# A change to a kernel

A Trainium2 kernel in raw Bass. Each change is traced through the code before it is run; then its result is given, and at the end why.

## The inputs

From the reference program:

~~~python
kernel_name = 'mk_gnn_resnorm_d4_gnn_r64_39b743'
~~~

The reference program's inputs, by name, type and shape:

~~~text
x: float32 [50000, 128]
src: int32 [25000]
dst: int32 [25000]
edge_weight: float32 [25000]
edge_weight1: float32 [25000, 1]
L0_gnn_W_edge: float32 [257, 128]
L0_gnn_b_edge: float32 [128]
L0_gnn_W_node: float32 [256, 128]
L0_gnn_b_node: float32 [128]
L1_gnn_q_w0: float32 [128, 128]
L1_gnn_q_b0: float32 [128]
L1_gnn_k_w0: float32 [128, 128]
L1_gnn_k_b0: float32 [128]
L1_gnn_v_w0: float32 [128, 128]
L1_gnn_v_b0: float32 [128]
L1_gnn_s_w0: float32 [128, 128]
L1_gnn_s_b0: float32 [128]
L1_gnn_q_w1: float32 [128, 128]
L1_gnn_q_b1: float32 [128]
L1_gnn_k_w1: float32 [128, 128]
L1_gnn_k_b1: float32 [128]
L1_gnn_v_w1: float32 [128, 128]
L1_gnn_v_b1: float32 [128]
L1_gnn_s_w1: float32 [128, 128]
L1_gnn_s_b1: float32 [128]
L2_gnn_W_l: float32 [128, 128]
L2_gnn_b_l: float32 [128]
L2_gnn_W_r: float32 [128, 128]
L2_gnn_b_r: float32 [128]
L2_gnn_W_e: float32 [1, 128]
L2_gnn_att: float32 [4, 32]
L2_gnn_bias: float32 [128]
L2_gnn_ln_w: float32 [128]
L2_gnn_ln_b: float32 [128]
L3_gnn_W: float32 [128, 128]
~~~

## The kernel

This version passes the check below. Parts that the changes do not touch are left out, as marked.

~~~python
from contextlib import ExitStack
import concourse.bass as bass
from concourse import mybir
from concourse.alu_op_type import AluOpType as ALU
F32 = mybir.dt.float32
BF16 = mybir.dt.bfloat16
I32 = mybir.dt.int32
U8 = mybir.dt.uint8
ACT = mybir.ActivationFunctionType
AX_X = mybir.AxisListType.X
P = 128
NODES, EDGES = 50000, 25000
TILE = 512
STEPS = 49
# ... lines 15 to 17 left out
COLS = EDGE_ROWS // P
HALF = COLS // 2
FAR = float(2 ** 100)
# ... lines 21 to 35 left out
class Step:
    def __init__(self, i, c):
        self.i, self.c = i, c
    def tile(self, lag):
        t = Tile(self.i, self.c - lag)
        return None if isinstance(t.n, int) and not 0 <= t.n < STEPS else t
    def group(self, lag):
        g = Tile(self.i, self.c - lag)
        if isinstance(g.n, int) and not 0 <= g.n <= STEPS:
            return None, 0, 0
        return g, (0 if self.tile(lag) else 2), (3 if self.tile(lag + 1) else 2)
def run_steps(lag, step):
    for c in range(STEPS + lag):
        step(Step(0, c))
def tiles_in_slot(s, slots=2):
    return (STEPS + slots - 1 - s) // slots
def wait(eng, sem, value):
    if not (isinstance(value, int) and value <= 0):
        eng.wait_ge(sem, value)
# ... lines 55 to 72 left out
def setup(nc, io, h):
    with ExitStack() as ctx:
        ctx.enter_context(nc.cleanup_on_exit())
        sem = lambda name: nc.alloc_semaphore("i_" + name)
# ... lines 77 to 80 left out
        here, prior = sb("here", [HALF, 2 * P], I32), sb("prior", [HALF, 2 * P], I32)
        goes_here, far_here = sb("goes_here", [HALF, 2 * P], U8), sb("far_here", [HALF, 2 * P], BF16)
        ew1, ewsum = sb("ew1", [P, COLS]), sb("ewsum", [P, 1])
# ... lines 84 to 119 left out
        def _(sp):
# ... lines 121 to 134 left out
            for n in range(STEPS):
                if n == src_slots:
                    sp.wait_ge(masks_stored, 32)
                    sp.dma_start(h.cont[:, :], h.cont_flat.to_broadcast([P, EDGE_ROWS])).then_inc(conts_landed, 16)
# ... lines 139 to 159 left out
        def _(dve):
            links = [0]
            def link(ins):
                links[0] += 1
                ins.then_inc(chain, 1)
                dve.wait_ge(chain, links[0])
            nc.vector.memset(h.w_edge_row[:, :], 0.0)
            nc.vector.memset(h.w_e_row[:, :], 0.0).then_inc(rows_zero, 1)
# ... lines 168 to 184 left out
            nc.vector.tensor_scalar(far_here[:, :], goes_here[:, :], -1.0, FAR, ALU.add, ALU.mult).then_inc(masks_ready, 1)
# ... lines 186 to 226 left out
            nc.vector.tensor_reduce(ewsum[:, :], ew1[:, :], AX_X, ALU.add).then_inc(sum_ready, 1)
            dve.wait_ge(place_ready, STEPS)
# ... lines 229 to 262 left out
            link(nc.vector.scalar_tensor_tensor(out=h.b_self[:, :], in0=rowm[:, 0:1], scalar=h.col("w_e"),
                                                in1=h.blr[:, :], op0=ALU.mult, op1=ALU.add))
# ... lines 265 to 334 left out
        def _(pool):
# ... lines 336 to 339 left out
            for k in range(4 * (EARLY_TILES + ROW_SLOTS)):
                wait(pool, hit_ready, k - 4 * (EARLY_TILES + ROW_SLOTS) + STEPS)
# ... lines 342 to 359 left out
def free_of_stores(eng, t, g, a, b, node_stored, edge_stored):
    if a == 0:
        wait(eng, node_stored[g.slot], 16 * g.half)
    if b == 3:
        e = Tile(g.i, g.c - 1)
        wait(eng, edge_stored[e.slot], 16 * e.half)
def store_group(sp, g, a, b, t, table, xo, out_ready, node_stored, edge_stored):
# ... lines 367 to 369 left out
    if a == 0:
        sp.dma_start(node_rows(table, g.n), xo[:, g.slot, 0:2, :]).then_inc(node_stored[g.slot], 16)
    if b == 3:
        e = Tile(g.i, g.c - 1)
        sp.dma_start(edge_rows(table, e.n), by_row(xo[:, g.slot, 2, :])).then_inc(edge_stored[e.slot], 16)
def all_stored(sp, node_stored, edge_stored):
    for s in range(2):
        sp.wait_ge(node_stored[s], 16 * tiles_in_slot(s))
        sp.wait_ge(edge_stored[s], 16 * tiles_in_slot(s))
# ... lines 379 to 383 left out
def dst_rows_by(n):
    early = 4 * EARLY_TILES
    return min(4 * STEPS, early + -(-(4 * STEPS - early) * n // (STEPS - ROW_SLOTS)))
# ... lines 387 to 391 left out
def layer0(nc, io, h):
    with ExitStack() as ctx:
        ctx.enter_context(nc.cleanup_on_exit())
        sem = lambda name: nc.alloc_semaphore("e_" + name)
        sb = lambda name, shape, dt=F32: ctx.enter_context(nc.sbuf_tensor(name, shape, dt))
        ps = lambda name, banks: ctx.enter_context(nc.psum_tensor(name, [P, banks, TILE], F32))
        x0, x1 = io["x0"], io["x1"]
        edge_slots, cen_slots = 3, 3
        edgeT = sb("edgeT", [P, edge_slots, 2, TILE])
        xn, nodeT = sb("xn", [P, 2, 2, TILE]), sb("nodeT", [P, 2, 2, TILE])
        erow = sb("erow", [P, 2, TILE])
# ... lines 403 to 407 left out
        psT, psZ, psY, psE = ps("psT", 2), ps("psZ", 1), ps("psY", 3), ps("psE", 2)
        node_landed, erow_landed, node_stored, edge_stored, xb_stored = [
            [sem(f"{n}{s}") for s in range(2)] for n in (
                "node_landed", "erow_landed", "node_stored", "edge_stored", "xb_stored")]
        (e_turned, n_turned, e_kept, n_kept, erow_zero, z_ready, z01_ready, msg_ready, red_ready, yn_ready, ye_ready,
         y01_ready, lr_ready, te_ready, tn_ready, ee_ready, en_ready, ce_ready, cn_ready, sq_ready, var_ready,
         lnv_ready, rstd_ready, out_ready, xb_ready, masked, last_landed) = map(sem, (
             "e_turned", "n_turned", "e_kept", "n_kept", "erow_zero", "z_ready", "z01_ready", "msg_ready", "red_ready",
# ... lines 416 to 420 left out
        def _(pool):
            def step(t):
                n = t.tile(0).n
                pool.wait_ge(e_turned, n + 1)
                soon = n + ROW_SLOTS
                if soon < STEPS:
                    pool.wait_ge(h.xs0_landed[soon % ROW_SLOTS], 64 * (soon // ROW_SLOTS))
                    for j in range(4):
                        gather_src(pool, io, h, 4 * soon + j)
                for k in range(dst_rows_by(n), dst_rows_by(n + 1)):
                    pool.wait_ge(h.xd0_landed[k // 4 % EARLY_TILES], 64 * (k // 4 // EARLY_TILES))
                    gather_dst(pool, io, h, k)
            run_steps(0, step)
        @block.sync
        def _(sp):
# ... lines 436 to 439 left out
            def step(t):
                now, (g, a, b) = t.tile(0), t.group(4)
                if now:
                    s = now.slot
                    wait(sp, n_turned, now.n - 1)
                    sp.dma_start(xn[:, s, :, :], node_rows(x0, now.n)).then_inc(node_landed[s], 16)
                    wait(sp, z_ready, now.n - 1)
                    sp.dma_start(erow[0:1, s, :], io["ew"][:, bass.ds(now.n * TILE, TILE)]).then_inc(erow_landed[s], 16)
                store_group(sp, g, a, b, t, x1, xo, out_ready, node_stored, edge_stored)
                if g and a == 0:
                    sp.wait_ge(xb_ready, g.n + 1)
                    sp.dma_start(node_rows(io["x1b"], g.n), xb[:, g.slot, :, :]).then_inc(xb_stored[g.slot], 16)
            run_steps(5, step)
            all_stored(sp, node_stored, edge_stored)
# ... lines 454 to 457 left out
        def _(pe):
# ... lines 459 to 473 left out
            def step(t):
                soon, now, last, old = t.tile(-1), t.tile(0), t.tile(1), t.tile(2)
                if now:
# ... lines 477 to 484 left out
                    pe.wait_ge(erow_landed[now.slot], 16 * (now.half + 1))
                    wait(pe, ce_ready, now.n - 2)
                    wait(pe, msg_ready, now.n)
                    nc.tensor.matmul(psZ[:, 0, :], h.w["w_src"][:, :], edgeT[:, e, 1, :], start=True, stop=False)
                    nc.tensor.matmul(psZ[:, 0, :], h.w["w_dst"][:, :], edgeT[:, e, 0, :], start=False, stop=False)
                    nc.tensor.matmul(psZ[:, 0, :], h.w_edge_row[:, :], erow[:, now.slot, :],
                                     start=False, stop=True).then_inc(z_ready, 1)
# ... lines 492 to 506 left out
                if old:
                    pe.wait_ge(te_ready, old.n + 1)
                    wait(pe, msg_ready, old.n + 3 if now else STEPS)
                    centred(psZ[:, 0, :], tT[:, 2, :]).then_inc(ee_ready, 1)
                if last:
                    pe.wait_ge(red_ready, last.n + 1)
                    wait(pe, lr_ready, last.n + 1)
                    nc.tensor.matmul(psY[:, 2, :], h.w["w_node"][:, :], edgeT[:, last.at(edge_slots), 0, :],
# ... lines 515 to 517 left out
            run_steps(2, step)
        @block.scalar
        def _(act):
            nc.scalar.preload_act_table_set(LN_EXP)
            def keep_edges(e):
                act.wait_ge(e_turned, e.n + 1)
                wait(act, te_ready, e.n - edge_slots + 1)
                nc.scalar.activation(edgeT[:, e.at(edge_slots), :, :], psT[:, :, :], ACT.Copy).then_inc(e_kept, 1)
            def step(t):
# ... lines 527 to 542 left out
                if now:
                    act.wait_ge(z_ready, now.n + 1)
                    wait(act, msg_ready, now.n)
                    nc.scalar.activation(z01[:, :], psZ[:, 0, :], ACT.Identity, bias=h.x01b_edge[:, :],
# ... lines 547 to 556 left out
                if old:
                    act.wait_ge(ee_ready, old.n + 1)
                    nc.scalar.activation(cen[:, g.at(cen_slots), 2, :], psZ[:, 0, :], ACT.Copy).then_inc(ce_ready, 1)
# ... lines 560 to 567 left out
            run_steps(4, step)
        @block.vector
        def _(dve):
            nc.vector.memset(erow[:, :, :], 0.0).then_inc(erow_zero, 1)
            def step(t):
                now, last, old = t.tile(0), t.tile(1), t.tile(2)
                (g, a, b), (g2, a2, b2), (g3, a3, b3) = t.group(1), t.group(2), t.group(3)
                if g:
# ... lines 576 to 578 left out
                    nc.vector.scalar_tensor_tensor(out=lr[:, a:b, :], in0=psY[:, a:b, :], scalar=h.col("b_node"),
# ... lines 580 to 585 left out
                if old:
                    wait(dve, ee_ready, old.n)
                    nc.vector.tensor_tensor(tT[:, 2, :], lr[:, 2, :], edgeT[:, old.at(edge_slots), 0, :],
                                            ALU.add).then_inc(te_ready, 1)
                if now:
# ... lines 591 to 593 left out
                    nc.vector.scalar_tensor_tensor(out=msg[:, :], in0=psZ[:, 0, :], scalar=h.col("b_edge"),
# ... lines 595 to 602 left out
                if g3:
                    dve.wait_ge(rstd_ready, g3.n + 1)
                    e = Tile(g3.i, g3.c - 1)
                    if a3 == 0:
                        wait(dve, node_stored[g3.slot], 16 * g3.half)
                    if b3 == 3:
                        wait(dve, edge_stored[e.slot], 16 * e.half)
# ... lines 610 to 613 left out
                    scale = rstd[:, g3.slot, 4 * a3:4 * b3].rearrange("p (b o) -> p b o", o=1).to_broadcast(
# ... lines 615 to 618 left out
                    if a3 == 0:
# ... lines 620 to 622 left out
                        nc.vector.tensor_tensor(wide(xb[:, g3.slot, :, :]), wide(xo[:, g3.slot, 0:2, :]),
                                                h.s_b1c[:, :].rearrange("p (o f) -> p o f", o=1).to_broadcast([P, 8, P]),
                                                ALU.add).then_inc(xb_ready, 1)
            run_steps(4, step)
# ... lines 627 to 642 left out
def conv(nc, io, h, layer):
    with ExitStack() as ctx:
        ctx.enter_context(nc.cleanup_on_exit())
        tag = f"c{layer}_"
        sem = lambda name: nc.alloc_semaphore(tag + name)
# ... lines 648 to 654 left out
        b_q, b_k, b_v = h.col(f"q_b{layer}"), h.col(f"k_b{layer}"), h.b_vs[:, layer:layer + 1]
# ... lines 656 to 661 left out
        last_rows, last_T = (sb("last_rows", [STEPS, P]), sb("last_T", [P, STEPS])) if spread else (None, None)
# ... lines 663 to 676 left out
        far_landed, src_landed, dst_landed, node_landed, x1n_landed, x1e_landed, node_stored, edge_stored = [
            [sem(f"{n}{s}") for s in range(2)] for n in
            ("far_landed", "src_landed", "dst_landed", "node_landed", "x1n_landed", "x1e_landed", "node_stored",
             "edge_stored")]
# ... lines 681 to 692 left out
        def _(pool):
# ... lines 694 to 697 left out
            def step(t):
                now = t.tile(0)
                if spread:
                    gather_rows(nc, pool, h, now, table, xs, src_landed, turned)
                else:
                    gather_pair(nc, pool, h, now, table, xs, xd, src_landed, dst_landed, turned, 4)
            run_steps(0, step)
        @block.sync
        def _(sp):
            def load_dst(e):
# ... lines 708 to 710 left out
                sp.dma_start(goes_on[:, s, 0:TILE - 1], h.cont_flat[:, here].to_broadcast([P, TILE - 1])
                             ).then_inc(on_landed[s], 16)
            def step(t):
                now, last, (g, a, b) = t.tile(0), t.tile(1), t.group(2)
                soon = t.tile(-1)
                if spread and now and isinstance(now.n, int) and now.n == 0:
                    load_dst(now)
                if spread and now and soon:
                    load_dst(soon)
                if now:
                    s = now.slot
                    wait(sp, turned, per_tile * (now.n - 1))
                    sp.dma_start(xn[:, s, :, :], node_rows(table, now.n)).then_inc(node_landed[s], 16)
                    if not layer:
                        here = bass.ds(now.n * TILE, TILE)
                        wait(sp, m_ready, now.n - 1)
                        sp.dma_start(h.far[:, here], io["far"][:, here].to_broadcast([P, TILE])
                                     ).then_inc(far_landed[s], 16)
                if layer:
                    u0 = t.group(0)[0]
                    if u0:
                        wait(sp, pren_ready, 2 * u0.n - 2)
                        sp.sem_inc(starts_sp, 1)
                        wait(sp, pree_ready, u0.n - 2)
                        sp.sem_inc(starts_sp, 1)
                    if now:
                        sp.dma_start(x1r[:, u0.slot, 0:2, :], node_rows(io["x1b"], now.n)).then_inc(x1n_landed[now.slot], 16)
                    if last:
                        sp.dma_start(by_row(x1r[:, u0.slot, 2, :]),
                                     edge_rows(io["x1"], last.n)).then_inc(x1e_landed[last.slot], 16)
                if layer:
                    store_group(sp, g, a, b, t, result, xo, out_ready, node_stored, edge_stored)
                    return
                if last:
                    sp.wait_ge(out_ready, last.n + 1)
                    sp.dma_start(node_rows(result, last.n), xo[:, last.slot, 0:2, :]).then_inc(node_stored[last.slot], 16)
                old = t.tile(3)
                if old:
                    sp.wait_ge(oute_ready, old.n + 1)
                    sp.dma_start(edge_rows(result, old.n), by_row(xe[:, old.slot, :])).then_inc(edge_stored[old.slot], 16)
            run_steps(3, step)
            all_stored(sp, node_stored, edge_stored)
        @block.tensor
        def _(pe):
# ... lines 755 to 786 left out
            def values(now):
# ... lines 788 to 793 left out
            def step_spread(t):
                now, old, soon = t.tile(0), t.tile(2), t.tile(-1)
                if now:
                    s = now.slot
                    if isinstance(now.n, int) and now.n == 0:
                        pe.wait_ge(last_landed, 16)
                        nc.tensor.transpose(psA[:, 0:STEPS], last_rows[:, :], h.w["ident"][0:STEPS, 0:STEPS]
# ... lines 801 to 808 left out
                if now:
# ... lines 810 to 818 left out
                    values(now)
                    own_rows(now, 1)
                    alike(now)
            def step(t):
                now, last = t.tile(0), t.tile(1)
                if now:
                    s = now.slot
                    turn(0, now, xs[:, s, :], src_landed[s], 64 * (now.half + 1))
                    turn(1, now, xd[:, s, :], dst_landed[s], 64 * (now.half + 1))
                    pe.wait_ge(turned_sb, 4 * now.n + 2)
                    wait(pe, kq_ready, now.n)
                    nc.tensor.matmul(psQ[:, :], w_q[:, :], xdT[:, s, :], start=True, stop=True).then_inc(q_ready, 1)
                    turn(2, now, xn[:, s, 0, :], node_landed[s], 16 * (now.half + 1))
                    turn(3, now, xn[:, s, 1, :], node_landed[s], 16 * (now.half + 1))
                    pe.wait_ge(q_sb, now.n + 1)
                    nc.tensor.matmul(psQ[:, :], w_k[:, :], xsT[:, s, :], start=True, stop=True).then_inc(k_ready, 1)
                    values(now)
                    own_rows(now, 0)
                    own_rows(now, 1)
                    alike(now)
                if last:
                    edge_products(last)
            run_steps(2 if spread else 1, step_spread if spread else step)
        @block.scalar
        def _(act):
# ... lines 844 to 848 left out
            def keep_edges(last):
                act.wait_ge(ee_ready, last.n + 1)
                wait(act, edge_stored[last.slot], 16 * last.half)
                nc.scalar.activation(xe[:, last.slot, :], psE[2][:, :], ACT.Relu).then_inc(oute_ready, 1)
            def scale_rows(t, g, a, b, first, end):
                act.wait_ge(rstd_ready, g.n + 1)
                free_of_stores(act, t, g, a, b, node_stored, edge_stored)
# ... lines 856 to 860 left out
            def step(t):
# ... lines 862 to 916 left out
                if now and not layer:
                    act.wait_ge(pren_ready, 2 * now.n + 2)
                    wait(act, node_stored[s], 16 * now.half)
                    nc.scalar.activation(xo[:, s, 0:2, :], pre[:, s, 0:2, :], ACT.Relu).then_inc(out_ready, 1)
            run_steps(2, step)
        @block.vector
        def _(dve):
# ... lines 924 to 932 left out
            if spread:
                dve.wait_ge(last_turned, 1)
                nc.vector.tensor_copy(last_T[:, :], psA[:, 0:STEPS]).then_inc(last_kept, 1)
# ... lines 936 to 947 left out
            def step(t):
                now, last, (g, a, b) = t.tile(0), t.tile(1), t.group(1)
                if last:
# ... lines 951 to 954 left out
                    if not layer:
                        dve.wait_ge(far_landed[s], 16 * (last.half + 1))
# ... lines 957 to 1007 left out
                if now and not layer:
                    wait(dve, out_ready, now.n - 1)
                    for k in range(2):
                        dve.wait_ge(en_ready, 2 * now.n + 1 + k)
                        nc.vector.tensor_tensor(by_row(pre[:, now.slot, k, :]), by_row(psE[k][:, :]),
                                                s_bias[:, :].rearrange("p (o f) -> p o f", o=1).to_broadcast([P, 4, P]),
# ... lines 1014 to 1020 left out
            run_steps(2 if layer else 1, step)
def is_tile(n):
    return 0 <= n < STEPS
def layer2(nc, io, h):
    with ExitStack() as ctx:
        ctx.enter_context(nc.cleanup_on_exit())
        sem = lambda name: nc.alloc_semaphore("g_" + name)
        sb = lambda name, shape, dt=F32: ctx.enter_context(nc.sbuf_tensor("g_" + name, shape, dt))
        ps = lambda name, banks: ctx.enter_context(nc.psum_tensor("g_" + name, [P, banks, TILE], F32))
        table = io["x2"]
        lag, ring, runs = 11, 12, 7
        heads, chunks, chunk = 4, 32, 112
        ends = lag + STEPS + 3
# ... lines 1034 to 1037 left out
        edgeT, nodeT = sb("edgeT", [P, 2, 2, TILE]), sb("nodeT", [P, 2, 2, TILE])
        xn, x2e = sb("xn", [P, 4, 2, TILE]), sb("x2e", [P, 4, TILE])
        erow = sb("erow", [P, 2, TILE])
        att_a, att_s = sb("att_a", [P, 36]), sb("att_s", [P, 36])
        values = sb("values", [P, ring, 2, TILE])
# ... lines 1043 to 1054 left out
        reach_row = sb("reach_row", [1, runs, heads, chunks + 1])
# ... lines 1056 to 1062 left out
        d_row, d_in = sb("d_row", [1, 2, heads, chunks + 1]), sb("d_in", [1, heads, chunks + 1])
        m_line, d_line = sb("m_line", [1, P]), sb("d_line", [1, P])
        psT, psP, psZ, psU, psA = ps("psT", 2), ps("psP", 2), ps("psZ", 2), ps("psU", 1), ps("psA", 1)
        src_landed, dst_landed, erow_landed, alike_stored, share_landed = [[sem(f"{n}{s}") for s in range(2)] for n in (
# ... lines 1067 to 1080 stand in the diff
             "pre1n_ready", "pre1e_ready", "sq1_ready", "var1_ready", "lnv1_ready", "rstd1_ready", "n1_ready",
             "n1n_turned", "n1e_turned", "affn_ready", "affe_ready", "fn_ready", "fe_ready", "pre2n_ready",
             "pre2e_ready", "sq2_ready", "var2_ready", "lnv2_ready", "rstd2_ready", "x3_ready", "x4_ready", "x4a_ready",
             "top_done", "m_rows", "m_lined", "m_cols", "args_ready", "exps_ready", "sums_done", "d_rows", "d_lined",
# ... lines 1085 to 1090 left out
        def _(pool):
            def step(t):
                now = t.tile(0)
                s = now.slot
                wait(pool, src_landed[s], 64 * now.half)
                wait(pool, dst_landed[s], 64 * now.half)
                wait(pool, e_turned, now.n - 1)
                for k, columns, landed in ((0, h.dst_row, dst_landed), (1, h.src_row, src_landed)):
# ... lines 1099 to 1105 stand in the diff
                sp.dma_start(far[chunks * k:chunks * (k + 1), :, :],
# ... lines 1107 to 1114 stand in the diff
                    load_weights(c + 1)
                e = c + 1 - lag
                if is_tile(e):
                    s, k = divmod(e, runs)
                    sp.wait_ge(shares_stored, 16 * (s + 1))
                    wait(sp, agg_ready, e - 1)
                    for head in range(heads):
                        sp.dma_start(share[chunks * head:chunks * (head + 1), e % 2, :, :],
                                     shares[s, :, head:head + 1, k * TILE:(k + 1) * TILE].rearrange("i o n -> o i n")
                                     .to_broadcast([chunks, 3, TILE])).then_inc(share_landed[e % 2], 16)
                if is_tile(e):
# ... lines 1126 to 1129 left out
                if is_tile(c - 1):
# ... lines 1131 to 1136 left out
                if s is not None:
# ... lines 1138 to 1140 left out
                    sp.dma_start(packed[:, :, :], by_chunk(logits, s)).then_inc(packed_landed, 16)
                e3 = c - 3 - lag
                if is_tile(e3):
                    sp.wait_ge(x3_ready, e3 + 1)
                    sp.dma_start(node_rows(io["x3"], e3), x3o[:, 0:2, :]).then_inc(node_stored, 16)
                    sp.dma_start(edge_rows(io["x3"], e3), by_row(x3o[:, 2, :])).then_inc(edge_stored, 16)
                    sp.wait_ge(x4_ready, e3 + 1)
                    sp.wait_ge(x4a_ready, e3 + 1)
                    sp.dma_start(node_rows(io["out"], e3), x4o[:, :, :]).then_inc(out_stored, 16)
                s = run_at(c, runs + 2)
                if s is not None:
                    sp.wait_ge(shares_ready, s + 1)
                    sp.dma_start(by_chunk(shares, s), expo[:, :, :]).then_inc(shares_stored, 16)
            sp.wait_ge(node_stored, 16 * STEPS)
            sp.wait_ge(edge_stored, 16 * STEPS)
            sp.wait_ge(out_stored, 16 * STEPS)
        @block.tensor
        def _(pe):
# ... lines 1159 to 1178 left out
            pe.wait_ge(att_ready, 1)
            pe.wait_ge(reach_kept, runs)
            turn_edges(0)
            for c in range(ends):
                now, last = is_tile(c), is_tile(c - 1)
                e0, e1, e2 = c - lag, c - 1 - lag, c - 2 - lag
                if now:
# ... lines 1186 to 1188 left out
                    nc.tensor.matmul(psZ[:, 0, :], h.w["w_l"][:, :], edgeT[:, c % 2, 1, :], start=True, stop=True)
                    nc.tensor.matmul(psZ[:, 1, :], h.w["w_l"][:, :], edgeT[:, c % 2, 0, :],
                                     start=True, stop=True).then_inc(v_ready, 1)
                if last:
# ... lines 1193 to 1200 left out
                    nc.tensor.matmul(psA[0:36, 0, :], att_s[:, :], zsl[:, :], start=False, stop=True).then_inc(a_ready, 1)
                if is_tile(e0):
                    pe.wait_ge(node_landed[e0 % 4], 16 * (e0 // 4 + 1))
                    wait(pe, e_kept, min(c + 1, STEPS))
# ... lines 1205 to 1207 left out
                if is_tile(e1):
# ... lines 1209 to 1216 left out
                if s is not None:
                    pe.wait_ge(top_done, s + 1)
                    pe.wait_ge(a_kept, min(c, STEPS))
                    rows_of(psA[:, 0, :], [m_here[:, chunk - 1:chunk]]).then_inc(m_rows, 1)
                s = run_at(c, runs + 2)
                if s is not None:
                    pe.wait_ge(sums_done, s + 1)
                    pe.wait_ge(a_kept, min(c, STEPS))
                    rows_of(psA[:, 0, :], [c_here[:, chunk - 1:chunk], d_here[:, chunk - 1:chunk]]).then_inc(d_rows, 1)
                if is_tile(e2):
                    pe.wait_ge(n1_ready, e2 + 1)
                    pe.wait_ge(n_kept, min(e0 + 1, STEPS))
                    for k in range(2):
                        ins = turned_rows(psT[:, k, :], n1[:, k, :])
                    ins.then_inc(n1n_turned, 1)
                    pe.wait_ge(pre1e_ready, min(e1 + 1, STEPS))
# ... lines 1233 to 1242 stand in the diff
                if s is not None:
                    pe.wait_ge(m_lined, s + 1)
                    nc.tensor.matmul(psA[:, 0, P:P + 1], m_line[:, :], ones[:, :], start=True, stop=True).then_inc(m_cols, 1)
                s = run_at(c, runs + 2)
# ... lines 1247 to 1250 left out
                if is_tile(e2):
                    pe.wait_ge(affn_ready, e2 + 1)
                    pe.wait_ge(pre1n_ready, min(e1 + 1, STEPS))
# ... lines 1254 to 1258 left out
                if is_tile(c + 1):
# ... lines 1260 to 1263 left out
                if is_tile(e0):
# ... lines 1265 to 1272 left out
        def _(act):
            nc.scalar.preload_act_table_set(LN_EXP)
            def keep_edges(n):
                act.wait_ge(e_turned, n + 1)
                wait(act, zs_ready, n - 1)
                nc.scalar.activation(edgeT[:, n % 2, :, :], psT[:, :, :], ACT.Copy).then_inc(e_kept, 1)
            act.wait_ge(far_landed, 16 * heads)
            keep_edges(0)
            for c in range(ends):
                now, last = is_tile(c), is_tile(c - 1)
                e0, e1, e2, e3 = (c - k - lag for k in range(4))
                if is_tile(e1):
# ... lines 1285 to 1288 left out
                if is_tile(e1):
                    act.wait_ge(agg_ready, e1 + 1)
                    wait(act, fe_ready, e1 - 1)
                    nc.scalar.activation(ge[:, :], agg[:, e1 % 2, :], ACT.Gelu, bias=h.col("g_bias")).then_inc(ge_ready, 1)
                if is_tile(e0):
# ... lines 1294 to 1296 left out
                if now:
                    act.wait_ge(v_ready, c + 1)
                    wait(act, agg_ready, c - ring + 1)
                    nc.scalar.activation(values[:, c % ring, :, :], psZ[:, :, :], ACT.Identity,
                                         bias=h.col("b_l")).then_inc(v_kept, 1)
# ... lines 1302 to 1305 left out
                if is_tile(e1):
                    nc.scalar.preload_act_table_set(LN_EXP)
                if is_tile(e3):
# ... lines 1309 to 1319 left out
                if is_tile(e2):
                    act.wait_ge(n1n_turned, e2 + 1)
                    wait(act, en_ready, min(e1 + 1, STEPS))
                    nc.scalar.activation(affT[:, 0:2, :], psT[:, :, :], ACT.Identity, bias=h.col("ln_b"),
                                         scale=h.col("ln_w")).then_inc(affn_ready, 1)
                    act.wait_ge(n1e_turned, e2 + 1)
                    wait(act, ee_ready, min(e1 + 1, STEPS))
                    nc.scalar.activation(affT[:, 2, :], psU[:, 0, :], ACT.Identity, bias=h.col("ln_b"),
                                         scale=h.col("ln_w")).then_inc(affe_ready, 1)
                if is_tile(e1):
# ... lines 1330 to 1333 left out
                if is_tile(e3):
                    act.wait_ge(rstd2_ready, e3 + 1)
                    wait(act, out_stored, 16 * e3)
# ... lines 1337 to 1340 left out
                if now:
                    act.wait_ge(zs_ready, c + 1)
                    wait(act, zsl_ready, c)
                    nc.scalar.activation(low[:, :], psZ[:, 1, :], ACT.Identity, bias=h.x2b_self[:, :],
# ... lines 1345 to 1349 left out
                if is_tile(c + 1):
                    keep_edges(c + 1)
                if is_tile(e1):
# ... lines 1353 to 1359 left out
                if is_tile(e2):
                    act.wait_ge(pre2n_ready, e2 + 1)
                    act.wait_ge(pre2e_ready, e2 + 1)
                    act.wait_ge(var1_ready, min(e2 + 2, STEPS))
                    nc.scalar.activation(sq2[:, :, :], pre2[:, :, :], ACT.Square).then_inc(sq2_ready, 1)
        @block.vector
        def _(dve):
            links = [0]
            def link(ins):
                links[0] += 1
                ins.then_inc(chain, 1)
                dve.wait_ge(chain, links[0])
            def scaled(dst, src, factors, blocks, ready):
                scale = factors.rearrange("p (b o) -> p b o", o=1).to_broadcast([P, 4 * blocks, P])
# ... lines 1374 to 1380 left out
            def running_maximum(s):
                dve.wait_ge(packed_landed, 16 * (s + 1))
                wait(dve, exps_ready, s)
                link(nc.vector.scalar_tensor_tensor(out=own[:, :], in0=far_at(s), scalar=FAR, in1=packed[:, 1, :],
# ... lines 1385 to 1387 left out
                nc.vector.tensor_tensor_scan(m_here[:, :], far_at(s), top[:, :], -FAR, ALU.add,
                                             ALU.max).then_inc(top_done, 1)
            def maximum_between_chunks(s):
# ... lines 1391 to 1394 left out
                link(nc.vector.tensor_tensor_scan(flat(m_in[:, :, :]), flat(reach_row[:, s, :, :]), flat(m_row[:, :, :]),
                                                  -FAR, ALU.add, ALU.max))
# ... lines 1397 to 1399 left out
            def exponents(s):
                dve.wait_ge(m_cols, s + 1)
                wait(dve, shares_stored, 16 * s)
# ... lines 1403 to 1427 left out
            def weights(s):
# ... lines 1429 to 1431 left out
                                                    in1=d_here[:, :], op0=ALU.mult, op1=ALU.add))
                link(nc.vector.tensor_scalar(den[:, :], den[:, :], DEN_EPS, None, ALU.add))
                link(nc.vector.reciprocal(rden[:, :], den[:, 1:chunk + 1]))
                link(nc.vector.tensor_tensor(expo[:, 0, :], expo[:, 0, :], den[:, 0:chunk], ALU.mult))
                nc.vector.tensor_tensor(expo[:, :, :], expo[:, :, :],
# ... lines 1437 to 1450 stand in the diff
            dve.wait_ge(far_landed, 16 * heads)
            for s in range(runs):
                nc.vector.tensor_tensor_scan(reach[:, s, :], far_at(s), zeros[:, :], 0.0, ALU.add,
                                             ALU.min).then_inc(reach_ready, 1)
            dve.wait_ge(reach_turned, 1)
            for s in range(runs):
                nc.vector.tensor_copy(reach_row[:, s, :, 1:chunks + 1],
# ... lines 1458 to 1460 left out
            for c in range(ends):
                now = is_tile(c)
                e0, e1, e2, e3 = (c - k - lag for k in range(4))
                if is_tile(e2):
# ... lines 1465 to 1468 left out
                if is_tile(e3):
# ... lines 1470 to 1478 left out
                if is_tile(e0):
                    v = values[:, e0 % ring, :, :]
# ... lines 1481 to 1489 left out
                if is_tile(e1):
# ... lines 1491 to 1506 left out
                if is_tile(e3):
                    dve.wait_ge(rstd2_ready, e3 + 1)
                    wait(dve, node_stored, 16 * e3)
                    wait(dve, edge_stored, 16 * e3)
                    scaled(x3o[:, :, :], pre2[:, :, :], rstd2[:, 8:20], 3, x3_ready)
                    wait(dve, out_stored, 16 * e3)
                    scaled(x4o[:, 1:2, :], pre2[:, 1:2, :], rstd2[:, 4:8], 1, x4_ready)
                if is_tile(e1):
# ... lines 1515 to 1523 left out
                if is_tile(e2):
                    wait(dve, x3_ready, e2)
                    wait(dve, x4_ready, e2)
                    wait(dve, x4a_ready, e2)
                    wait(dve, sq2_ready, e2)
                    dve.wait_ge(fn_ready, e2 + 1)
                    nc.vector.tensor_tensor(pre2[:, 0:2, :], psP[:, :, :], xn[:, e2 % 4, :, :],
# ... lines 1531 to 1539 stand in the diff
                    nc.vector.scalar_tensor_tensor(out=zsl[:, :], in0=psZ[:, 1, :], scalar=h.b_self[:, :],
                                                   in1=low[:, :], op0=ALU.add, op1=ALU.max).then_inc(zsl_ready, 1)
                    dve.wait_ge(z_added, c + 1)
                    nc.vector.scalar_tensor_tensor(out=zl[:, :], in0=z[:, :], scalar=0.2, in1=z[:, :],
                                                   op0=ALU.mult, op1=ALU.max).then_inc(zl_ready, 1)
                if is_tile(e2):
# ... lines 1546 to 1548 left out
def layer3(nc, io, h):
    with ExitStack() as ctx:
        ctx.enter_context(nc.cleanup_on_exit())
        sem = lambda name: nc.alloc_semaphore("f_" + name)
# ... lines 1553 to 1572 left out
        def _(pool):
            def step(t):
                now, old = t.tile(0), t.tile(out_lag)
                if now:
                    s = now.at(in_slots)
                    wait(pool, src_landed[s], 64 * now.turn(in_slots))
                    wait(pool, turned, now.n - in_slots + 1)
                    for j in range(4):
                        pool.indirect_dma_start(out=quarters(xs[:, s, :])[j], out_offset=None, in_=table,
                                                in_offset=edge_index(h.src_row, now.n, j)).then_inc(src_landed[s], 16)
                if old:
                    s = old.at(out_slots)
                    wait(pool, scattered[s], 64 * old.turn(out_slots))
                    pool.wait_ge(out_ready, old.n + 1)
                    for j in range(4):
                        pool.indirect_dma_start(out=io["out"], out_offset=edge_index(h.end_i, old.n, j),
                                                in_=quarters(xo[:, s, :])[j],
                                                in_offset=None, bounds_check=NODE_ROWS - 1,
                                                oob_is_err=False).then_inc(scattered[s], 16)
            run_steps(out_lag, step)
# ... lines 1593 to 1595 left out
        def _(sp):
            def step(t):
                now = t.tile(0)
                s = now.at(in_slots)
                wait(sp, pre_ready, now.n - in_slots + 1)
                sp.dma_start(by_row(x3r[:, s, :]), edge_rows(table, now.n)).then_inc(x3_landed[s], 16)
                wait(sp, red_ready, now.n - in_slots + 1)
                sp.dma_start(cont[:, s, :], h.cont_flat[:, bass.ds(now.n * TILE, TILE)].to_broadcast([P, TILE])
                             ).then_inc(cont_landed[s], 16)
            run_steps(0, step)
        @block.tensor
        def _(pe):
            def step(t):
                now, last, old = t.tile(0), t.tile(1), t.tile(2)
                if old:
                    pe.wait_ge(relu_ready, old.n + 1)
                    wait(pe, pre_ready, old.n - 1)
                    for o, x in zip(quarters(psE[old.slot]), quarters(reluT[:, old.slot, :])):
                        ins = nc.tensor.matmul(o, x, h.w["center"][:, :], start=True, stop=True)
                    ins.then_inc(e_ready, 1)
                if last:
                    pe.wait_ge(red_ready, last.n + 1)
                    wait(pe, relu_ready, last.n - 1)
                    nc.tensor.matmul(psY[last.slot][:, :], h.w["w3t"][:, :], red[:, last.slot, :],
                                     start=True, stop=True).then_inc(y_ready, 1)
                if now:
                    s = now.at(in_slots)
                    pe.wait_ge(src_landed[s], 64 * (now.turn(in_slots) + 1))
                    wait(pe, red_ready, now.n - 1)
                    for o, x in zip(quarters(psT[now.slot]), quarters(xs[:, s, :])):
                        ins = nc.tensor.transpose(o, x, h.w["ident"][:, :])
                    ins.then_inc(turned, 1)
            run_steps(2, step)
        @block.scalar
        def _(act):
            nc.scalar.preload_act_table_set(LN_EXP)
            def step(t):
                last, old, oldest = t.tile(1), t.tile(2), t.tile(3)
                if last:
                    act.wait_ge(y_ready, last.n + 1)
                    wait(act, e_ready, last.n - 1)
                    nc.scalar.activation(reluT[:, last.slot, :], psY[last.slot][:, :], ACT.Relu).then_inc(relu_ready, 1)
                if oldest:
                    act.wait_ge(var_ready, oldest.n + 1)
                    wait(act, rstd_ready, oldest.n)
                    nc.scalar.activation(lnv[:, :], var[:, :], ACT.Ln, bias=h.eps[:, :],
                                         scale=1.0 / P).then_inc(lnv_ready, 1)
                    act.wait_ge(lnv_ready, oldest.n + 1)
                    wait(act, out_ready, oldest.n)
                    nc.scalar.activation(rstd[:, :], lnv[:, :], ACT.Exp, scale=-0.5).then_inc(rstd_ready, 1)
                if old:
                    act.wait_ge(pre_ready, old.n + 1)
                    wait(act, var_ready, old.n)
                    nc.scalar.activation(sq[:, :], pre[:, old.slot, :], ACT.Square).then_inc(sq_ready, 1)
            run_steps(3, step)
        @block.vector
        def _(dve):
            def step(t):
                now, old, oldest = t.tile(0), t.tile(2), t.tile(3)
                if oldest:
                    dve.wait_ge(sq_ready, oldest.n + 1)
                    wait(dve, rstd_ready, oldest.n)
                    nc.vector.tensor_reduce(var[:, :], by_row(sq[:, :]), AX_X, ALU.add).then_inc(var_ready, 1)
                if old:
                    s = old.at(in_slots)
                    dve.wait_ge(e_ready, old.n + 1)
                    dve.wait_ge(x3_landed[s], 16 * (old.turn(in_slots) + 1))
                    wait(dve, out_ready, old.n - 1)
                    nc.vector.scalar_tensor_tensor(out=pre[:, old.slot, :], in0=x3r[:, s, :], scalar=2.0,
                                                   in1=psE[old.slot][:, :], op0=ALU.mult,
                                                   op1=ALU.add).then_inc(pre_ready, 1)
                if oldest:
                    s = oldest.at(out_slots)
                    dve.wait_ge(rstd_ready, oldest.n + 1)
                    wait(dve, scattered[s], 64 * oldest.turn(out_slots))
                    scale = rstd[:, :].rearrange("p (b o) -> p b o", o=1).to_broadcast([P, 4, P])
                    nc.vector.tensor_tensor(by_row(xo[:, s, :]), by_row(pre[:, oldest.slot, :]), scale,
                                            ALU.mult).then_inc(out_ready, 1)
                if now:
                    s = now.at(in_slots)
                    dve.wait_ge(turned, now.n + 1)
                    dve.wait_ge(cont_landed[s], 16 * (now.turn(in_slots) + 1))
                    wait(dve, y_ready, now.n - 1)
                    wait(dve, red_ready, now.n)
                    first = 0.0 if isinstance(now.n, int) and now.n == 0 else red[:, 1 - now.slot, TILE - 1:TILE]
                    nc.vector.tensor_tensor_scan(red[:, now.slot, :], cont[:, s, :], psT[now.slot][:, :],
                                                 first, ALU.mult, ALU.add).then_inc(red_ready, 1)
            run_steps(3, step)
def build(nc, io):
    with ExitStack() as ctx:
# ... lines 1686 to 1689 left out
        h.col = lambda name: h.cols[:, names_of_columns().index(name):names_of_columns().index(name) + 1]
# ... lines 1691 to 1695 left out
        h.w_edge_row, h.w_e_row = square("w_edge_row"), square("w_e_row")
# ... lines 1697 to 1703 left out
        h.ends, h.last_row = sb("ends", [P, COLS]), sb("last_row", [STEPS, 4], I32)
# ... lines 1705 to 1722 left out
def layout(inputs):
# ... lines 1724 to 1739 left out
    out = {
# ... lines 1741 to 1747 left out
        "ew1": padded(a["edge_weight1"], 0).reshape(1, -1),
# ... lines 1749 to 1751 left out
        "w_l": a["L2_gnn_W_l"], "w_r": a["L2_gnn_W_r"], "w_e_row": a["L2_gnn_W_e"],
# ... lines 1753 to 1758 left out
        "b_l": a["L2_gnn_b_l"], "b_r": a["L2_gnn_b_r"], "w_e": a["L2_gnn_W_e"], "att": a["L2_gnn_att"],
# ... lines 1760 to 1769 left out
    io = {n: nc.dram_tensor(f"in_{n}", s, t, kind="ExternalInput").ap() for n, (s, t) in shapes.items()}
    for name in ("x1", "h1", "x2", "x3"):
        io[name] = nc.dram_tensor(f"table_{name}", (TABLE_ROWS, P), F32, kind=kinds or "Internal").ap()
# ... lines 1773 to 1784 left out
~~~

## The check

Each version is built for the chip and then run in the instruction-level simulator with its race detector on. The run must end, and the outputs must be finite and agree with the reference within bounds. A version can fail by a data race, a semaphore race, a deadlock, NaN or inf, wrong values, a read of memory that it has not written, or a refusal by the build. The simulator fills memory that was never written with NaN and refuses most reads of bytes that still belong to an earlier tile.

## Change 1, to the kernel above

~~~diff
--- before.py
+++ after.py
@@ -1067,14 +1067,14 @@
             "src_landed", "dst_landed", "erow_landed", "alike_stored", "share_landed")]
         node_landed, x2e_landed = [[sem(f"{n}{s}") for s in range(4)] for n in ("node_landed", "x2e_landed")]
         run_stored = [sem(f"run_stored{s}") for s in range(2)]
-        (far_landed, packed_landed, shares_stored, node_stored, edge_stored, out_stored, chain, zero_ready, att_ready,
+        (factored, term_ready, far_landed, packed_landed, shares_stored, node_stored, edge_stored, out_stored, chain, zero_ready, att_ready,
          reach_ready, reach_turned, reach_kept, e_turned, n_turned, e_kept, n_kept, v_ready, v_kept, z_ready, z_added, zs_ready, low_ready,
          zl_ready, zsl_ready, a_ready, a_kept, weighed, summed, agg_ready, y_ready, gn_ready, ge_ready, en_ready,
          ee_ready, pre1n_ready, pre1e_ready, sq1_ready, var1_ready, lnv1_ready, rstd1_ready, n1_ready, n1n_turned,
          n1e_turned, affn_ready, affe_ready, fn_ready, fe_ready, pre2n_ready, pre2e_ready, sq2_ready, var2_ready,
          lnv2_ready, rstd2_ready, x3_ready, x4_ready, x4a_ready, top_done, m_rows, m_lined, m_cols, args_ready, exps_ready,
          sums_done, d_rows, d_lined, d_cols, shares_ready) = map(sem, (
-             "far_landed", "packed_landed", "shares_stored", "node_stored", "edge_stored", "out_stored", "chain",
+             "factored", "term_ready", "far_landed", "packed_landed", "shares_stored", "node_stored", "edge_stored", "out_stored", "chain",
              "zero_ready", "att_ready", "reach_ready", "reach_turned", "reach_kept", "e_turned", "n_turned", "e_kept", "n_kept",
              "v_ready", "v_kept", "z_ready", "z_added", "zs_ready", "low_ready", "zl_ready", "zsl_ready", "a_ready", "a_kept",
              "weighed", "summed", "agg_ready", "y_ready", "gn_ready", "ge_ready", "en_ready", "ee_ready",
@@ -1099,7 +1099,19 @@
                     for j in range(4):
                         pool.indirect_dma_start(out=quarters(xd_xs[:, s, k, :])[j], out_offset=None, in_=table,
                                                 in_offset=edge_index(columns, now.n, j)).then_inc(landed[s], 16)
-            run_steps(0, step)
+            def add_weights(n):
+                pool.wait_ge(erow_landed[n % 2], 16 * (n // 2 + 1))
+                nc.gpsimd.tensor_scalar(erow[:, n % 2, :], erow[:, n % 2, :], h.col("w_e"), h.col("b_r"), ALU.mult,
+                                        ALU.add).then_inc(factored, 1)
+                pool.wait_ge(factored, n + 1)
+                pool.wait_ge(v_kept, n + 1)
+                nc.gpsimd.tensor_tensor(erow[:, n % 2, :], erow[:, n % 2, :], values[:, n % ring, 0, :],
+                                        ALU.add).then_inc(term_ready, 1)
+            for n in range(STEPS + 1):
+                if is_tile(n):
+                    step(Step(0, n))
+                if is_tile(n - 1):
+                    add_weights(n - 1)
         @block.sync
         def _(sp):
             for k in range(heads):
@@ -1107,8 +1119,9 @@
                              io["far"].rearrange("o (s c j) -> (o c) s j", s=runs, c=chunks)).then_inc(far_landed, 16)
             sp.wait_ge(zero_ready, 1)
             def load_weights(n):
-                wait(sp, z_ready, n - 1)
-                sp.dma_start(erow[0:1, n % 2, :], io["ew1"][:, n * TILE:(n + 1) * TILE]).then_inc(erow_landed[n % 2], 16)
+                wait(sp, z_added, n - 1)
+                sp.dma_start(erow[:, n % 2, :], io["ew1"][:, n * TILE:(n + 1) * TILE]
+                             .to_broadcast([P, TILE])).then_inc(erow_landed[n % 2], 16)
             load_weights(0)
             for c in range(ends):
                 if is_tile(c + 1):
@@ -1233,10 +1246,8 @@
                     turned_rows(psU[:, 0, :], n1[:, 2, :]).then_inc(n1e_turned, 1)
                 if now:
                     pe.wait_ge(v_kept, c + 1)
-                    pe.wait_ge(erow_landed[c % 2], 16 * (c // 2 + 1))
-                    nc.tensor.matmul(psZ[:, 0, :], h.w["w_r"][:, :], edgeT[:, c % 2, 0, :], start=True, stop=False)
-                    nc.tensor.matmul(psZ[:, 0, :], h.w_e_row[:, :], erow[:, c % 2, :],
-                                     start=False, stop=True).then_inc(z_ready, 1)
+                    nc.tensor.matmul(psZ[:, 0, :], h.w["w_r"][:, :], edgeT[:, c % 2, 0, :],
+                                     start=True, stop=True).then_inc(z_ready, 1)
                     nc.tensor.matmul(psZ[:, 1, :], h.w_lr[:, :], edgeT[:, c % 2, 0, :],
                                      start=True, stop=True).then_inc(zs_ready, 1)
                 s = run_at(c, runs + 1)
@@ -1437,14 +1448,12 @@
                                         rden[:, :].rearrange("p (o j) -> p o j", o=1).to_broadcast([P, 3, chunk]),
                                         ALU.mult).then_inc(shares_ready, 1)
             nc.vector.memset(att_a[:, :], 0.0)
-            nc.vector.memset(att_s[:, :], 0.0)
+            link(nc.vector.memset(att_s[:, :], 0.0))
             nc.vector.memset(zeros[:, :], 0.0)
             nc.vector.memset(ones[:, :], 1.0)
             nc.vector.memset(m_row[:, :, :], -FAR)
             nc.vector.memset(d_row[:, :, :, :], 0.0)
-            nc.vector.memset(reach_row[:, :, :, :], -FAR)
-            link(nc.vector.memset(erow[:, :, :], 0.0))
-            link(nc.vector.memset(erow[32:33, :, :], 1.0))
+            link(nc.vector.memset(reach_row[:, :, :, :], -FAR))
             every_head = h.att_m[:, :].rearrange("p (h f) -> p h f", h=heads)[:, :, 0]
             nc.vector.tensor_copy(att_a[:, 0:heads], every_head).then_inc(zero_ready, 1)
             nc.vector.tensor_copy(att_s[:, 32:32 + heads], every_head).then_inc(att_ready, 1)
@@ -1531,9 +1540,9 @@
                                             ALU.add).then_inc(pre2n_ready, 1)
                 if now:
                     dve.wait_ge(z_ready, c + 1)
-                    dve.wait_ge(v_kept, c + 1)
+                    dve.wait_ge(term_ready, c + 1)
                     wait(dve, zl_ready, c)
-                    nc.vector.tensor_tensor(z[:, :], psZ[:, 0, :], values[:, c % ring, 0, :],
+                    nc.vector.tensor_tensor(z[:, :], psZ[:, 0, :], erow[:, c % 2, :],
                                             ALU.add).then_inc(z_added, 1)
                     dve.wait_ge(low_ready, c + 1)
                     wait(dve, a_ready, c)
~~~

### Trace

1. The diff, hunk by hunk.
 - Semaphores: `factored` and `term_ready` go first in both the tuple and the name list.
 - Pool: `run_steps(0, step)` becomes a loop over n = 0..49 that calls `step(Step(0, n))` and then `add_weights(n - 1)`. The latter touches `erow[:, n % 2, :]`, `values[:, n % ring, 0, :]`, `h.cols`, `erow_landed`, `v_kept`, `factored` and `term_ready`.
 - SP: `load_weights` waits on `z_added` instead of `z_ready`, and fills all 128 partitions of the erow slot.
 - PE: the `erow_landed` wait and the `w_e_row` matmul go; one matmul into psZ bank 0 has start and stop True.
 - DVE setup: both erow memsets go; the links move to `att_s` and `reach_row`.
 - DVE loop: the `v_kept` wait becomes `term_ready`, and z adds `erow[:, c % 2, :]` instead of values.

2. Names and counts. Both lists take the two names in the same leading positions, so every later name keeps its semaphore. The names get the prefix `g_`. Is the limit of semaphores near? The visible lists of layer2 hold well under a hundred, and each layer enters `cleanup_on_exit`. Two more fit on what is printed.

3. Arithmetic. Formerly psZ bank 0 held W_r·x + w_e_row^T·erow, with row 0 of erow the weight and row 32 equal to 1.0. The filling of `w_e_row` is in left-out lines. Around it, `values` carries `b_l` through its bias, and `b_self` is rowm·`w_e` + `blr`, so the edge term still lacks w_e·weight and b_r. The new code forms weight·w_e + b_r, then adds values (with b_l), then W_r·x. The tile layout is feature on partitions and edge along the free dimension, as `bias=h.col("b_l")` shows, so [P, 1] scalars broadcast correctly. `h.col("w_e")` is used in setup. `h.col("b_r")` needs an entry in `names_of_columns()`, which is left out; layout lists `b_r` beside `b_l`, `w_e` and `att`, which suggests a column without proving one.

4. Legality. `nc.gpsimd.tensor_scalar` reads SBUF and two fp32 [P, 1] scalars; `tensor_tensor` has three SBUF operands. The Trainium skill's GPSIMD reference forbids PSUM, and no operand here is in PSUM; erow and values are `sb` tensors. DVE's z has one PSUM input (psZ) and one SBUF input, inside the one-PSUM-input rule. The DMA source is a [1, 512] DRAM slice broadcast to [P, 512], the form already used for `cont_flat`; a source may repeat. The destination names each element once.

5. Pool chain inside a tile, n = 0. `erow_landed[0]` ≥ 16, tensor_scalar in place, factored = 1, wait 1, `v_kept` ≥ 1, tensor_tensor, term_ready = 1. The second instruction reads what the first wrote, and `pool.wait_ge(factored, n + 1)` stands between them. Only that one instruction increments factored, so n = 24 waits for 25 and n = 48 for 49, each met by one increment only.

6. Can the load overwrite erow too early? Tile n uses slot n % 2. `load_weights(2)` waits `z_added` ≥ 1, meaning DVE has finished z for tile 0, the last reader of slot 0. DVE had waited `term_ready` ≥ 1, which follows both Pool instructions on that slot. A middle trip, n = 25, waits for 24, the z of tile 23, slot 1. The last, n = 48, waits for 47, tile 46, slot 0. Loads 0 and 1 have no wait, and nothing touched erow earlier since both memsets left. For `erow_landed[0]` the next 16 is issued only after Pool passed its wait for the previous 16, so partial counts of two DMAs never mix.

7. Is each byte of erow written before it is read? The DMA now writes partitions 0 to 127 and columns 0 to 511 of the slot. Pool waits for the full multiple: n = 1 waits 16 on slot 1, n = 48 waits 16·25 = 400 on slot 0. Tiles 0, 2, ..., 48 give 25 loads there, so the count agrees.

8. The values ring. Pool reads slot n % 12 after `v_kept` ≥ n + 1. ACT rewrites that slot for tile n + 12 after `agg_ready` ≥ n + 1. The aggregation of tile n is at DVE trip n + 11 or later, after DVE passed `dve.wait_ge(term_ready, c + 1)` at trip n. The chain Pool add, term_ready, DVE, agg_ready, ACT protects the new read, taking agg_ready as DVE's; its increment is in left-out lines, but `v = values[...]` stands in DVE's e0 block. For n = 0: ACT at c = 12 waits agg_ready ≥ 1, DVE trip 11, after term_ready 1. DVE's own later reads of values lose the direct `v_kept` wait, but term_ready n + 1 comes from a Pool instruction issued behind `pool.wait_ge(v_kept, n + 1)`, so the order carries through.

9. Does Pool's new position cause a cycle? PE's `turn_edges(c + 1)` at the end of trip c needs gather c + 1. Before it Pool runs `add_weights(c - 1)`, which needs v_kept = c, made by ACT in trip c - 1 from PE's v matmul early in trip c - 1. DVE's z of trip c needs `add_weights(c)`, behind `step(c + 1)`, which waits e_turned ≥ c (tile c - 1 turned) and earlier landings in its slot. Both are behind. Start: step 0, step 1 (e_turned ≥ 0, skipped), add 0 after turn_edges(0), keep_edges(0) and v. End: n = 49 skips step and runs add 48.

10. Does SP's stricter wait cause a cycle? At trip c SP waits z_added ≥ c, DVE's z of trip c - 1. That z needs the weights of tile c - 1, issued at SP trip c - 2. DVE's earlier blocks in trip c - 1 need shares for e0 = c - 1 - lag, issued at SP trip c - 2, and stores of tiles below e3 = c - 4 - lag, also issued by trip c - 2. SP's trip c - 1 ends by waiting for x3_ready and x4_ready of DVE trip c - 1, which stand before z. For the runs, packed and shares transfers at SP trip c - 1 precede this wait. The left-out DVE calls of the run helpers are not visible, but a cycle would need DVE trip c - 1 to consume what SP issues at trip c before z; no printed line does so.

11. Removed PE wait. It guarded only the erow matmul. psZ bank 0 is written with start=True after `pe.wait_ge(v_kept, c + 1)`, so ACT has finished reading it. DVE reads after `z_ready`, now attached to the single matmul. z_added still reports the release of the bank; the next reuse wait is left out and untouched.

12. DVE setup. The two erow links were the drain before `tensor_copy(att_a[:, 0:heads], ...)`. Now `link(memset(att_s))` waits chain 1 and `link(memset(reach_row))` waits chain 2. The Vector queue is strict FIFO, and the second link stands after att_a, att_s, zeros, ones, m_row and d_row, so all are complete. The number of links stays two. `zero_ready` and `att_ready` stay on the copies.

13. Weighing. The riskiest new access is Pool's read of `values`, closed by DVE's term_ready wait ahead of agg_ready; next is the erow reload, closed by `wait(sp, z_added, n - 1)`. What remains open is the unseen column `b_r` and the unseen row 32 of `w_e_row`, both consistent with the printed algebra. The forecast is a pass.

Verdict before the run: it passes the check (chance of passing: 87 in 100).

### Result

The version passed the check. It also gave the right result on a Trainium2 chip.

## Why change 1 passed

A near version failed with a data race:

~~~text
RaceCondition: Single-core race (core 0)
WRITE(g_att_a) without proper synchronization with prior op WRITE(g_att_a) which is DVE instruction #2034, but this WRITE is only synchronized with DVE instructions through #2033.
Prior Instruction I-35717 : DVE Memset out=[dt.float32@g_att_a_set:[[36, 128], [1, 36]]] mode=Const constant=0 
Current Instruction I-35724 : DVE TensorCopy out=[dt.float32@g_att_a_set:[[36, 128], [1, 4]]] in=[dt.float32@att_m_set:[[128, 128], [32, 4]]]  update:S[g_zero_ready]++1
~~~

From that version to this one:

~~~diff
--- before.py
+++ after.py
@@ -1449,10 +1449,10 @@
                                         ALU.mult).then_inc(shares_ready, 1)
             nc.vector.memset(att_a[:, :], 0.0)
-            nc.vector.memset(att_s[:, :], 0.0)
+            link(nc.vector.memset(att_s[:, :], 0.0))
             nc.vector.memset(zeros[:, :], 0.0)
             nc.vector.memset(ones[:, :], 1.0)
             nc.vector.memset(m_row[:, :, :], -FAR)
             nc.vector.memset(d_row[:, :, :, :], 0.0)
-            nc.vector.memset(reach_row[:, :, :, :], -FAR)
+            link(nc.vector.memset(reach_row[:, :, :, :], -FAR))
             every_head = h.att_m[:, :].rearrange("p (h f) -> p h f", h=heads)[:, :, 0]
             nc.vector.tensor_copy(att_a[:, 0:heads], every_head).then_inc(zero_ready, 1)
~~~

The easiest place to break is the DVE setup. The change deletes two erow memsets, and each carried a `link`. Those links were also what ordered `memset(att_a[:, :], 0.0)` before `tensor_copy(att_a[:, 0:heads], every_head)`, which overwrites four of its 36 columns.

The near version lacks exactly the two wrappers on the `att_s` and `reach_row` memsets. Its message names the pair: the Memset of `g_att_a` (I-35717, DVE #2034) and the TensorCopy (I-35724), synchronized only through #2033, one instruction short.

Here `link(nc.vector.memset(reach_row[:, :, :, :], -FAR))` increments `chain` and makes DVE wait before the copies. It follows every setup memset, so it covers both the `att_a` and the `att_s` copies. The link on `att_s` alone also covers them. That the link on `reach_row` alone suffices is not run.

The rule comes from the message and the VectorE skill page: program order on DVE does not order dependent accesses, a semaphore wait does. The page measured read-after-write; this pair is write-after-write.

The new Pool work holds by `pool.wait_ge(factored, n + 1)`, `dve.wait_ge(term_ready, c + 1)` and `wait(sp, z_added, n - 1)`.

The trace in hindsight. The forecast was right. Step 12 decided it: it saw that the removed links also drained the other memsets.

Step 6 is false in "Loads 0 and 1 have no wait": both stand behind `sp.wait_ge(zero_ready, 1)`; only the `z_added` wait is skipped.

Step 10 is false in "trip c - 1 ends by waiting for x3_ready and x4_ready": on run trips `sp.wait_ge(shares_ready, s + 1)` comes later, and its DVE caller is left out.

Step 2's count is 69 listed names plus 20 in slots, 89. Steps 3, 8, 10 and 11 lean on left-out lines (`b_r` and `w_e_row`, the `agg_ready` increment, the run helpers, psZ reuse). The pass settles these for this input.

To carry over. When a memset wrapped in a completion wait is deleted from a Vector setup sequence, list every earlier write that the same wait ordered before a later overlapping access, and find the wait that now covers each.
